# A change to a kernel

A Trainium2 kernel in raw Bass. Each change is traced through the code before it is run; then its result is given, and at the end why.

## The inputs

From the reference program:

~~~python
kernel_name = 'mk_xattn_seq_d4_seqx_r4_6b86f1'
~~~

The reference program's inputs, by name, type and shape:

~~~text
x: float32 [4, 512, 256]
ctx_1024: float32 [4, 512, 256]
mask_BxS2_ik0: int32 [4, 512]
L0_xattn_W_Q: float32 [1024, 256]
L0_xattn_b_Q: float32 [1024]
L0_xattn_W_K: float32 [1024, 256]
L0_xattn_b_K: float32 [1024]
L0_xattn_W_V: float32 [1024, 256]
L0_xattn_b_V: float32 [1024]
L0_xattn_W_O: float32 [256, 1024]
L0_xattn_b_O: float32 [256]
L1_xattn_Wt: float32 [256, 256]
L1_xattn_bt: float32 [256]
L1_xattn_Wv: float32 [256, 256]
L1_xattn_bv: float32 [256]
L1_xattn_Wg: float32 [256, 512]
L1_xattn_bg: float32 [256]
L1_xattn_gamma: float32 [256]
L1_xattn_beta: float32 [256]
L2_xattn_Wq: float32 [256, 256]
L2_xattn_bq: float32 [256]
L2_xattn_Wk: float32 [256, 256]
L2_xattn_bk: float32 [256]
L2_xattn_Wv: float32 [256, 256]
L2_xattn_bv: float32 [256]
L2_xattn_Wo: float32 [256, 256]
L2_xattn_bo: float32 [256]
L3_xattn_swq: float32 [256, 256]
L3_xattn_sbq: float32 [256]
L3_xattn_swk: float32 [256, 256]
L3_xattn_sbk: float32 [256]
L3_xattn_swv: float32 [256, 256]
L3_xattn_sbv: float32 [256]
L3_xattn_swo: float32 [256, 256]
L3_xattn_sbo: float32 [256]
L3_xattn_cwq: float32 [256, 256]
L3_xattn_cbq: float32 [256]
L3_xattn_cwk: float32 [256, 256]
L3_xattn_cbk: float32 [256]
L3_xattn_cwv: float32 [256, 256]
L3_xattn_cbv: float32 [256]
L3_xattn_cwo: float32 [256, 256]
L3_xattn_cbo: float32 [256]
L3_xattn_w1: float32 [256, 1024]
L3_xattn_b1: float32 [1024]
L3_xattn_w2: float32 [1024, 256]
L3_xattn_b2: float32 [256]
L3_xattn_g1: float32 [256]
L3_xattn_be1: float32 [256]
L3_xattn_g2: float32 [256]
L3_xattn_be2: float32 [256]
L3_xattn_g3: float32 [256]
L3_xattn_be3: float32 [256]
~~~

## The kernel

This version passes the check below. Parts that the changes do not touch are left out, as marked.

~~~python
from contextlib import ExitStack
import concourse.bass as bass
from concourse import mybir
ALU = mybir.AluOpType
ACT = mybir.ActivationFunctionType
F32 = mybir.dt.float32
F32R = mybir.dt.float32r
BF16 = mybir.dt.bfloat16
I32 = mybir.dt.int32
AX = mybir.AxisListType
B, S, D = 4, 512, 256
P = 128
NT = S // P
DT = D // P
# ... lines 15 to 18 left out
DH = D // H
# ... lines 20 to 26 left out
CAUSAL, BANDED, FULL = range(3)
# ... lines 28 to 41 left out
def offsets(parts):
    at, out = 0, {}
# ... lines 44 to 69 left out
        kt, u = divmod(i, 2)
# ... lines 71 to 89 left out
def attention_jobs(a):
    jobs = [(a, "A", 0, qt, u) for qt in range(NT) for u in pieces(a, "A", qt)]
    for g in range(GROUPS):
        jobs += [(a,) + step for step in group_steps(a, g) if step[0] in "ABT"]
    return jobs
def plan_jobs():
    jobs = [("V0", 3), ("QK0", 0)]
    for p in range(PAIRS):
        jobs += [("QK0", p + 1)] if p + 1 < PAIRS else []
# ... lines 99 to 105 stand in the diff
    jobs += [("F1", j) for j in range(FT // 2)] + [("F2", j) for j in range(2)]
    pads = -len(jobs) % SLOTS
    at = jobs.index(("OC", 0))
    jobs[at:at] = [("pad", n) for n in range(pads)]
    return jobs
JOBS = plan_jobs()
JOB = {name: n for n, name in enumerate(JOBS)}
ROUNDS = len(JOBS) // SLOTS
# ... lines 114 to 120 stand in the diff
def build(nc, io, out):
    with ExitStack() as ctx:
        def sb(name, shape, dt=F32):
            return ctx.enter_context(nc.sbuf_tensor(name, shape, dt))
        def sem(name):
            return ctx.enter_context(nc.semaphore(name))
        ring = ctx.enter_context(nc.psum_tensor("ring", [P, SLOTS, 2, 512], F32))
        obank = ctx.enter_context(nc.psum_tensor("obank", [P, 2, 512], F32))
        def overlay(name, at, shape, dt=F32R):
            return nc.alloc_sbuf_tensor_at(name, shape, dt, offset=at)
# ... lines 131 to 135 left out
        q_all = overlay("q_all", at_qk, [P, GROUPS, 2, S])
# ... lines 137 to 141 left out
        w_sq = {n: sb("w_" + n, [P, DT, D]) for n in ("q2", "k2", "v2", "sq", "sk", "sv", "cq", "ck", "cv")}
# ... lines 143 to 146 left out
        tri = sb("tri", [P, P])
        ones = sb("ones", [P, P])
# ... lines 149 to 175 left out
        k_full = region_e[:, 0:1024].rearrange("p (t k) -> p t k", t=DT)
        q_full = region_e[:, 1024:2048].rearrange("p (t k) -> p t k", t=DT)
        k_parts_2 = overlay("k_parts_2", at_e + 2 * 4 * 2048, [P, 2, DT, S])
        k_parts_3 = overlay("k_parts_3", at_e + 3 * 4 * 2048, [P, 2, DT, S])
        q_parts = overlay("q_parts", at_q, [P, 2, DT, S])
# ... lines 181 to 185 left out
        v2 = region_d[:, 0:1024].rearrange("p (t n) -> p t n", t=NT)
# ... lines 187 to 194 left out
        k_cross = sb("k_cross", [P, DT, S])
# ... lines 196 to 221 left out
        spread = sb("spread", [P, DT, P])
        km = sb("km", [P, NT])
        degen = sb("degen", [P, NT])
        mean_o = sb("mean_o", [P, D])
        def col(name, t=0):
            return cols[:, COL[name] + t:COL[name] + t + 1]
# ... lines 228 to 250 left out
        spread_ready = sem("spread_ready")
        agree_max = sem("agree_max")
        rank_zeroed = sem("rank_zeroed")
        rank_ready = sem("rank_ready")
        text_bias = sem("text_bias")
        gate_product = sem("gate_product")
# ... lines 257 to 262 stand in the diff
        k_hi_ready = sem("k_hi_ready")
        keys_scaled = sem("keys_scaled")
        k_cross_high = sem("k_cross_high")
        q_half = sem("q_half")
        x_half = sem("x_half")
        q_full_ready = sem("q_full_ready")
        q_hi_ready = sem("q_hi_ready")
        q_stacked = [sem(f"q_stacked{g}") for g in range(GROUPS)]
        k_stacked = [sem(f"k_stacked{g}") for g in range(GROUPS)]
        tiles_reset = sem("tiles_reset")
        q_preset = sem("q_preset")
        mcol_ready = sem("mcol_ready")
        heads_ready = sem("heads_ready")
        heads0_ready = sem("heads0_ready")
        var_ready = sem("var_ready")
# ... lines 278 to 282 left out
        def slot(name):
            return ring[:, JOB[name] % SLOTS, :, :]
        def filled_by(name, b):
            return filled[JOB[name] % SLOTS], FIRST_ROUNDS + b * ROUNDS + JOB[name] // SLOTS + 1
        def drained_by(name, b):
            return drained[JOB[name] % SLOTS], FIRST_ROUNDS + b * ROUNDS + JOB[name] // SLOTS + 2
        def free_for(name, b):
            return drained[JOB[name] % SLOTS], FIRST_ROUNDS + b * ROUNDS + JOB[name] // SLOTS + 1
        def ends_fill(name):
            return filled[JOB[name] % SLOTS], 1
        def ends_drain(name):
            return drained[JOB[name] % SLOTS], 1
# ... lines 295 to 309 left out
        def _(sp):
            def load(dst, src, name):
                sp.dma_start(dst, src).then_inc(k_loaded[name], 16)
# ... lines 313 to 318 left out
            def load_mask(b):
                load(mask_i, io["mask"][b:b + 1, :].broadcast_to([P, S]), "mask")
            def stack_k(a, b, g, strips):
                for strip, part in strips:
                    for i in range(2):
                        at = 4 * DH * i + DH * strip
                        sp.dma_start(k_tiles[g][at:at + DH, :, :].bitcast(F32),
                                     k_parts_of[a][32 * g + DH * i:32 * g + DH * (i + 1), part, :, :].bitcast(F32)).then_inc(k_stacked[g], 16)
            def stack_q(a, b, g, strips):
                for strip, part in strips:
                    for i in range(2):
                        at = 4 * DH * i + DH * strip
                        sp.dma_start(q_tiles[g][at:at + DH, :, :].bitcast(F32),
                                     q_parts[32 * g + DH * i:32 * g + DH * (i + 1), part, :, :].bitcast(F32)).then_inc(q_stacked[g], 16)
            def stack(a, b):
                k_high, k_low, q_strips = ((0, 0), (3, 0)), ((1, 1),), ((0, 0), (1, 0), (3, 1))
                sp.wait_ge(*((k_hi_ready, (b + 1) * DT) if a == BANDED else drained_by(K_JOB[a], b)))
                if a == CAUSAL:
                    sp.wait_ge(tiles_reset, b * TILES_RESET + TILES_RESET)
                elif a == FULL:
                    sp.wait_ge(k_cross_high, b + 1)
                    sp.wait_ge(k_split, b * 2 + 2)
                    for g in range(GROUPS):
# ... lines 342 to 347 stand in the diff
                    for g in range(2, GROUPS):
                        stack_q(a, b, g, q_strips)
                    return
                else:
                    sp.wait_ge(*filled_by((a - 1, "B", GROUPS - 1, NT - 1, pieces(a - 1, "B", NT - 1)[-1]), b))
                    sp.wait_ge(q_preset, b * 2 * GROUPS + a * GROUPS)
                if a == BANDED:
                    stack_k(a, b, 0, k_high)
                    sp.wait_ge(*drained_by(K_JOB[a], b))
                    stack_k(a, b, 0, k_low)
                    sp.wait_ge(*drained_by(Q_JOB[a], b))
                    stack_q(a, b, 0, q_strips[2:])
                    stack_k(a, b, 1, k_high + k_low)
                    stack_q(a, b, 1, q_strips[2:])
                    for g in (2, 3):
                        stack_k(a, b, g, k_high + k_low)
                        stack_q(a, b, g, q_strips)
                    return
# ... lines 366 to 371 stand in the diff
                for g in (2, 3):
                    stack_q(a, b, g, q_strips)
            load_ctx(0)
            load(wv0, io["wv0"].rearrange("(t p) n -> p t n", p=P), "wv0")
            for n in ("t", "gt"):
                load(w_l1[n][:, :, :], io["w1_" + n].rearrange("(t p) n -> p t n", p=P), "lt")
# ... lines 378 to 384 left out
            for names, a, s in ((("q2", "k2", "v2"), CAUSAL, "l2"), (("sq", "sk", "sv"), BANDED, "ls"),
# ... lines 386 to 389 left out
            for b in range(B):
                sp.wait_ge(*filled_by(("V0", 3), b))
                if b:
                    sp.wait_ge(stored, b * 16)
                load(wo0, io["wo0"].rearrange("(t p) n -> p t n", p=P), "wo0")
                sp.wait_ge(exp0_done, (b + 1) * UNITS0)
                load(w_om, io["w_om"].rearrange("(t p) n -> p t n", p=P), "om")
                stack(CAUSAL, b)
                for j in range(2):
                    sp.wait_ge(*filled_by(("O0", j), b))
                load(wv0, io["wv0"].rearrange("(t p) n -> p t n", p=P), "wv0")
                stack(BANDED, b)
                sp.wait_ge(*filled_by(("KC",), b))
                sp.wait_ge(*filled_by(("VC", 0), b))
                sp.wait_ge(*filled_by(("VC", 1), b))
                sp.wait_ge(pooled_ready, b + 1)
                load_ctx((b + 1) % B)
                stack(FULL, b)
                sp.wait_ge(*filled_by((FULL, "B", GROUPS - 1, NT - 1, 1), b))
                sp.wait_ge(pv_done, b * PV_ITER + UNITS0 + 3 * UNITS - 1)
                load(w_f1, io["w_f1"].rearrange("(t p) n -> p t n", p=P), "ff")
                sp.wait_ge(pv_done, b * PV_ITER + UNITS0 + 3 * UNITS)
# ... lines 412 to 415 left out
                sp.wait_ge(out_drained, (b + 1) * OUT_ITER)
                load_mask((b + 1) % B)
                if b + 1 < B:
                    for j in range(FT // 2):
                        sp.wait_ge(*filled_by(("F1", j), b))
                    load_act(b + 1)
                    sp.wait_ge(norm_ready, (b + 1) * 5)
                    load_x(b + 1)
                sp.wait_ge(resid_ready, (b + 1) * 5)
                sp.dma_start(out[b].rearrange("(t p) d -> p t d", p=P), nat_x[:, :, :]).then_inc(stored, 16)
            sp.wait_ge(stored, B * 16)
        @block.gpsimd
        def _(pool):
            pool.memset(ones[:, :], 1.0).then_inc(setup_pool, 1)
# ... lines 430 to 435 left out
            pool.tensor_tensor(row("b2n"), row("b2n"), row("b2"), ALU.add).then_inc(setup_pool, 1)
            pool.tensor_tensor(row("b1n"), row("b1n"), row("cbo"), ALU.add).then_inc(setup_pool, 1)
            pool.wait_ge(setup_pool, 6)
            pool.wait_ge(k_loaded["ls"], 64)
            pool.tensor_scalar(w_sq["sk"][:, :, :], w_sq["sk"][:, :, :], DH ** -0.5, None, ALU.mult).then_inc(keys_scaled, 1)
            def wide_row(name):
                return row(name).broadcast_to([P, NT, D])
            with pool.Fori(0, B) as b:
                links = [0]
                def link(ins):
                    links[0] += 1
                    ins.then_inc(pool_link, 1)
                    pool.wait_ge(pool_link, b * POOL_LINKS + links[0])
                def put_ones(v):
                    one = ones[:, 0:NT * H].rearrange("p (t h) -> p t h", t=NT)
                    pool.tensor_tensor(v[:, :, :, DH], one, one, ALU.mult).then_inc(ones_ready, 1)
                def split_k(a):
                    if a == FULL:
                        pool.wait_ge(*drained_by(("KC",), b))
                        pool.wait_ge(k_cross_high, b + 1)
                        pool.tensor_tensor(q_parts[:, 1, :, :], k_cross[:, :, :], q_parts[:, 0, :, :], ALU.subtract).then_inc(k_split, 1)
                        return
                    pool.wait_ge(*drained_by(K_JOB[a], b))
                    pool.tensor_tensor(k_parts_of[a][:, 1, :, :], k_full, k_parts_of[a][:, 0, :, :], ALU.subtract).then_inc(k_split, 1)
                def reset_tiles():
                    pool.wait_ge(out_drained, b * OUT_ITER + PAIRS)
                    zeros = zero[:, 0:1].unsqueeze(2).broadcast_to([P, 4, S])
                    for h in range(2):
                        pool.tensor_tensor(q_all[:, 2 * h:2 * h + 2, :, :].rearrange("p g u q -> p (g u) q"), zeros, zeros, ALU.mult)\
                            .then_inc(tiles_reset, 1)
                    rows_of_k = cb("keyrows", S).unsqueeze(1).broadcast_to([P, 4, S])
                    pool.tensor_tensor(k_tiles_a[:, :, :], rows_of_k, zeros, ALU.add).then_inc(tiles_reset, 1)
                    for j in range(2):
                        pool.wait_ge(*filled_by(("O0", j), b))
                    pool.tensor_tensor(k_tiles_b[:, :, :], rows_of_k, zeros, ALU.add).then_inc(tiles_reset, 1)
                def preset_q(a):
                    table = slopes if a == BANDED else zero
                    for g in range(GROUPS):
# ... lines 474 to 476 left out
                        at = 2 * g if a == BANDED else 0
                        pool.tensor_tensor(q_tiles[g], table[:, at:at + 2].unsqueeze(2).broadcast_to([P, 2, S]),
                                           zero[:, 0:2].unsqueeze(2).broadcast_to([P, 2, S]), ALU.add).then_inc(q_preset, 1)
                pool.wait_ge(k_loaded["x"], b * 16 + 16)
                pool.tensor_tensor(x_nat[:, :, :], x_nat[:, :, :], wide_row("bo0"), ALU.add).then_inc(resid0_ready, 1)
                pool.wait_ge(*filled_by(("S0", PAIRS - 2, NT - 1), b))
                row32 = ident[:, 32:33]
                for out_of, n, table in ((0, S, ones[:, 0:1].broadcast_to([P, S])), (S, D, zero[:, 0:1].broadcast_to([P, D])),
                                         (S + D, D, row("bg").squeeze(1))):
# ... lines 486 to 491 stand in the diff
                    pool.tensor_tensor(nat_x[:, :, :], nat_x[:, :, :], wide_row(beta), ALU.add).then_inc(resid_ready, 1)
                pool.wait_ge(*filled_by((CAUSAL, "T", 0), b))
                residual(0, "ga1", "be1")
                pool.wait_ge(out_drained, b * OUT_ITER + PAIRS + 1)
                for name in (("cnt",), ("meanO",)):
                    pool.wait_ge(*drained_by(name, b))
                link(pool.tensor_tensor(nat_y[:, :, :], mean_o[:, :].unsqueeze(1).broadcast_to([P, NT, D]),
                                        degen[:, :].unsqueeze(2).broadcast_to([P, NT, D]), ALU.mult))
                pool.tensor_tensor(nat_y[:, :, :], nat_y[:, :, :], wide_row("bo2"), ALU.add).then_inc(base_ready, 1)
                preset_q(BANDED)
# ... lines 502 to 504 left out
                put_ones(v_of[BANDED])
                pool.wait_ge(norm_ready, b * 5 + 2)
                pool.tensor_tensor(nat_x[:, :, :], nat_n[:, :, :], wide_row("sbo"), ALU.add).then_inc(resid_ready, 1)
# ... lines 508 to 513 left out
        def _(act):
# ... lines 515 to 530 left out
            with act.Fori(0, B) as b:
                links = [0]
                def link(ins):
                    links[0] += 1
                    ins.then_inc(act_link, 1)
                    act.wait_ge(act_link, b * ACT_LINKS + links[0])
                def drain_qk(p):
# ... lines 538 to 540 left out
                    act.activation(qk0[:, p % 2, 1, :], src[:, 1, :], ACT.Identity, bias=col("bk0", p))\
                        .then_inc(*ends_drain(("QK0", p)))
                drain_qk(0)
                for p in range(PAIRS):
                    if p + 1 < PAIRS:
                        drain_qk(p + 1)
                    for kt in range(NT):
                        n = NT * p + kt
                        act.wait_ge(*drained_by(("S0", p, kt), b))
# ... lines 550 to 555 left out
                def drain_k(name, a, i, func):
                    act.wait_ge(*filled_by(name, b))
                    for dst in (k_parts_of[a][:, 0, :, :], k_full):
                        for t in range(DT):
                            ins = act.activation(dst[:, t, :], slot(name)[:, t, :], func, bias=kcol[:, i, t:t + 1], scale=DH ** -0.5)
                    ins.then_inc(*ends_drain(name))
                def high_q(n, bias):
                    name = Q_JOB[n]
                    for t in range(DT):
                        act.wait_ge(*((q_half, b * 3 + n + 1) if t == 0 else filled_by(name, b)))
                        act.activation(q_parts[:, 0, t, :], slot(name)[:, t, :], ACT.Identity if n else ACT.Relu, bias=col(bias, t)).then_inc(q_hi_ready, 1)
                def stack_q(a):
                    def strip(g, at, part):
                        for i in range(2):
                            row_of = 4 * DH * i + DH * at
                            act.dma_start(q_tiles[g][row_of:row_of + DH, :, :].bitcast(F32),
                                          q_parts[32 * g + DH * i:32 * g + DH * (i + 1), part, :, :].bitcast(F32)).then_inc(q_stacked[g], 16)
                    if a == CAUSAL:
                        act.wait_ge(tiles_reset, (b + 1) * TILES_RESET)
                    else:
# ... lines 576 to 582 stand in the diff
                    src = slot(("X", n))
                    for t in range(DT):
                        if gamma is None:
                            ins = act.activation(act_t[:, t, :], src[:, t, :], ACT.Copy)
                        else:
                            ins = act.activation(act_t[:, t, :], src[:, t, :], ACT.Identity, bias=col(beta, t), scale=col(gamma, t))
                        if t == 0:
                            ins.then_inc(x_half, 1)
                    ins.then_inc(*ends_drain(("X", n)))
                def rsqrt(n, sign, scale=1.0, eps=True):
                    act.wait_ge(var_ready, b * 5 + n + 1)
                    if eps:
                        link(act.activation(lnv[:, :], mv[:, :, 1], ACT.Ln, bias=epsc[:, 0:1]))
                    else:
                        link(act.activation(lnv[:, :], std1[:, :], ACT.Ln, scale=scale))
                    act.activation(std[:, :], lnv[:, :], ACT.Exp, scale=0.5 * sign).then_inc(rstd_ready, 1)
                act.wait_ge(pv_done, b * PV_ITER + UNITS0 - 2)
                drain_k(("K2",), CAUSAL, 0, ACT.Relu)
                act.wait_ge(*filled_by(("vpT",), b))
                act.activation(spread[:, :, :], slot(("vpT",))[:, 0, 0:D].rearrange("p (t n) -> p t n", t=DT), ACT.Copy)\
                    .then_inc(*ends_drain(("vpT",)))
# ... lines 604 to 606 left out
                act.activation(rank_l[0:1, :], slot(("agree",))[0:1, 0, :], ACT.Exp, bias=one_sum[0:1, 1:2], scale=2.0,
                               accum_out=one_sum[0:1, 2:3]).then_inc(*ends_drain(("agree",)))
                for j in range(2):
                    act.wait_ge(*filled_by(("gate", j), b))
                    act.activation(nat_n[:, 2 * j:2 * j + 2, :], slot(("gate", j))[:, :, D:2 * D], ACT.Sigmoid).then_inc(gate_ready, 1)
                def drain_v2(j):
                    act.wait_ge(*filled_by(("V2", j), b))
                    act.activation(v2[:, 2 * j:2 * j + 2, :], slot(("V2", j))[:, :, 0:D], ACT.Relu).then_inc(*ends_drain(("V2", j)))
# ... lines 615 to 620 left out
                def maxima_rows(a, g):
# ... lines 622 to 626 left out
                    ins.then_inc(*ends_drain((a, "T", g)))
                def exponentials(a, g, kt, u):
# ... lines 629 to 632 left out
                    if wide(a, "B", kt):
                        act.activation(e16[:, n % 4, :, 0:nq].rearrange("p (u i) q -> p i u q", u=2),
                                       slot((a, "B", g, kt, u))[:, :, 0:2 * nq].rearrange("p i (u q) -> p i u q", u=2), ACT.Exp)\
                            .then_inc(*ends_drain((a, "B", g, kt, u)))
                        return
                    act.activation(e16[:, n % 4, 2 * u:2 * u + 2, 0:nq], slot((a, "B", g, kt, u))[:, :, 0:nq], ACT.Exp)\
                        .then_inc(*ends_drain((a, "B", g, kt, u)))
                def high_k_cross():
                    for g in range(GROUPS):
                        act.wait_ge(q_stacked[g], (b * 3 + BANDED + 1) * 96)
                    act.wait_ge(*drained_by(("KC",), b))
                    for t in range(DT):
                        ins = act.activation(q_parts[:, 0, t, :], k_cross[:, t, :], ACT.Copy)
                    ins.then_inc(k_cross_high, 1)
                def attention(a):
                    for g in range(GROUPS):
                        for kind, *which in group_steps(a, g):
                            if kind == "T":
                                maxima_rows(a, *which)
                            if (a, kind) == (BANDED, "T") and which[0] == 2:
                                high_k_cross()
                            if kind == "B":
                                if which == [0, 2 if a == CAUSAL else 3, 0]:
                                    for k in range(1, GROUPS):
                                        act.wait_ge(k_stacked[k], (b * 3 + a + 1) * 96)
                                exponentials(a, *which)
                high_q(0, "bq2")
                stack_q(CAUSAL)
                attention(CAUSAL)
                rsqrt(1, +1, scale=D / (D - 1), eps=False)
                drain_x(2)
                act.wait_ge(*filled_by(("KS",), b))
                for t in range(DT):
                    act.activation(k_parts_of[BANDED][:, 0, t, :], slot(("KS",))[:, t, :], ACT.Identity, bias=kcol[:, 1, t:t + 1]).then_inc(k_hi_ready, 1)
                high_q(1, "sbq")
                stack_q(BANDED)
                attention(BANDED)
# ... lines 670 to 674 left out
                stack_q(FULL)
# ... lines 676 to 678 left out
                for j in range(FT // 2):
                    act.wait_ge(*filled_by(("F1", j), b))
                    for i in range(2):
                        ins = act.activation(hid[:, 2 * j + i, :], slot(("F1", j))[:, i, :], ACT.Gelu, bias=col("b1", 2 * j + i))
                    ins.then_inc(*ends_drain(("F1", j)))
# ... lines 684 to 687 left out
        def _(dve):
# ... lines 689 to 693 left out
            dve.tensor_copy(tri[:, :], c[:, CST["tri"]:CST["tri"] + P]).then_inc(setup_dve, 1)
# ... lines 695 to 697 left out
            def drain_v0(t, fill, at):
                dve.wait_ge(*fill)
                dve.tensor_tensor(v0[t], ring[:, at, :, :].rearrange("p a n -> p (a n)"),
                                  row("bv0", 4).rearrange("p a n -> p (a n)"), ALU.add).then_inc(drained[at], 1)
            def mask_and_mean(n, link):
# ... lines 703 to 710 left out
                dve.tensor_scalar(pooled[:, :], small[:, 0:2], 1.0 / S, None, ALU.mult).then_inc(pooled_ready, 1)
                dve.wait_ge(pooled_ready, n + 1)
                dve.tensor_copy(spread[:, :, :], pooled[:, :].unsqueeze(2).broadcast_to([P, DT, P])).then_inc(spread_ready, 1)
            dve.wait_ge(k_loaded["small"], 32)
            dve.tensor_copy(spread[:, :, :], cols[:, COL["bt"]:COL["bt"] + DT].unsqueeze(2).broadcast_to([P, DT, P])).then_inc(text_bias, 1)
# ... lines 716 to 725 left out
            dve.tensor_tensor(row("bg").squeeze(1), obank[:, 0, D:2 * D], row("bg").squeeze(1), ALU.add).then_inc(gate_weights, 1)
            mask_and_mean(0, first_link)
            assert first_links[0] == FIRST_LINKS, first_links
            with dve.Fori(0, B) as b:
                links = [0]
                def link(ins):
                    links[0] += 1
                    ins.then_inc(dve_link, 1)
                    dve.wait_ge(dve_link, FIRST_LINKS + b * DVE_LINKS + links[0])
# ... lines 735 to 741 left out
                dve.wait_ge(*drained_by(("V0", 3), b))
                def scale_v(n):
# ... lines 744 to 748 left out
                    dve.tensor_tensor(vs0[:, n % 4, :, :], v0[kt][:, 2 * DK0 * p:2 * DK0 * (p + 1)].rearrange("p (h c) -> p h c", h=2),
                                      rs0[:, n, :].unsqueeze(2).broadcast_to([P, 2, DK0]), ALU.mult).then_inc(vs_ready, 1)
# ... lines 751 to 753 left out
                for n in range(UNITS0):
# ... lines 755 to 763 left out
                    ins.then_inc(*ends_drain(("S0", p, kt)))
# ... lines 765 to 769 left out
                dve.tensor_tensor(vp_b[:, :], slot(("vp",))[:, 0, 0:D], row("bv1").squeeze(1), ALU.add).then_inc(*ends_drain(("vp",)))
# ... lines 771 to 774 left out
                def drain_v(name, bias, dst):
                    for j in range(2):
# ... lines 777 to 780 left out
                        ins.then_inc(*ends_drain((name, j)))
# ... lines 782 to 806 left out
                def drain_o0(j):
                    dve.wait_ge(*filled_by(("O0", j), b))
                    dve.scalar_tensor_tensor(out=nat_x[:, 2 * j:2 * j + 2, :], in0=slot(("O0", j))[:, :, 0:D], scalar=nanfix[:, 3:4],
                                             in1=x_nat[:, 2 * j:2 * j + 2, :], op0=ALU.add, op1=ALU.add)\
                        .then_inc(*ends_drain(("O0", j)))
                def mask_v(t):
                    dve.tensor_scalar(v_of[CAUSAL][:, t, :, 0:DH], v2[:, t, :].rearrange("p (h c) -> p h c", h=H),
                                      km[:, t:t + 1], None, ALU.mult)
                    dve.tensor_scalar(v_of[CAUSAL][:, t, :, DH], ones[:, 0:H],
                                      km[:, t:t + 1], None, ALU.mult).then_inc(vmask_ready, 1)
# ... lines 817 to 820 left out
                dve.tensor_copy(u_b[:, :], slot(("uv",))[:, 0, 0:D]).then_inc(*ends_drain(("uv",)))
                drain_o0(1)
                dve.wait_ge(*filled_by(("agree",), b))
                link(dve.tensor_reduce(one_sum[0:1, 0:1], slot(("agree",))[0:1, 0, :], AX.X, ALU.max))
                dve.tensor_scalar(one_sum[0:1, 1:2], one_sum[0:1, 0:1], -2.0, None, ALU.mult).then_inc(agree_max, 1)
                dve.wait_ge(*drained_by(("agree",), b))
                dve.wait_ge(rank_zeroed, (b + 1) * 3)
                link(dve.reciprocal(one_sum[0:1, 3:4], one_sum[0:1, 2:3]))
                dve.tensor_scalar(rank_r[0:1, :], region_q[0:1, 1024:1024 + 2 * D], one_sum[0:1, 3:4], None, ALU.mult).then_inc(rank_ready, 1)
                def weighted(j):
                    part = slice(2 * j, 2 * j + 2)
                    dve.wait_ge(gate_ready, b * 2 + j + 1)
                    dve.tensor_tensor(nat_y[:, part, :], slot(("gate", j))[:, :, 0:D], nat_n[:, part, :], ALU.mult)\
                        .then_inc(*ends_drain(("gate", j)))
                def fused(j):
                    part = slice(2 * j, 2 * j + 2)
                    dve.wait_ge(*drained_by(("gate", j), b))
                    return dve.tensor_tensor(nat_y[:, part, :], nat_y[:, part, :], nat_x[:, part, :], ALU.add)
                weighted(0)
                link(fused(0))
                weighted(1)
                moments(0)
                link(fused(1))
# ... lines 844 to 860 stand in the diff
                        dve.wait_ge(q_hi_ready, (b * 3 + n) * DT + t + 1)
                        ins = dve.scalar_tensor_tensor(out=q_parts[:, 1, t, :], in0=slot(name)[:, t, :], scalar=col(bias, t),
                                                       in1=q_parts[:, 0, t, :], op0=ALU.add, op1=ALU.subtract)
                    ins.then_inc(*ends_drain(name))
                def maxima(a, g, qt, u):
                    _, nk = seen(a, qt)
                    name = (a, "A", g, qt, u)
                    dve.wait_ge(*filled_by(name, b))
                    if wide(a, "A", qt):
                        dve.tensor_reduce(nmax[:, qt, :].rearrange("p (u i) -> p i u", u=2),
                                          slot(name)[:, :, 0:2 * nk].rearrange("p i (u k) -> p i u k", u=2), AX.X, ALU.max, negate=True)\
                            .then_inc(*ends_drain(name))
                        return
                    dve.tensor_reduce(nmax[:, qt, 2 * u:2 * u + 2], slot(name)[:, :, 0:nk], AX.X, ALU.max, negate=True)\
                        .then_inc(*ends_drain(name))
                def maxima_cols(a, g):
                    high, low = (mcol[:, g % 2, :, :, i:i + 65:64] for i in (32, 33))
                    top = nmax[:, :, :].rearrange("p t (u i) -> p t u i", u=2)
                    dve.wait_ge(*drained_by((a, "A", g, NT - 1, pieces(a, "A", NT - 1)[-1]), b))
                    link(dve.tensor_copy(high, top))
                    dve.tensor_tensor(low, top, high, ALU.subtract).then_inc(mcol_ready, 1)
                    dve.wait_ge(mcol_ready, b * 12 + a * GROUPS + g + 1)
                def head_out(a, g):
# ... lines 884 to 894 left out
                    link(dve.reciprocal(rsum[:, :], sums))
                    half = DH * (g % 2)
                    ins = dve.tensor_tensor(o_pack[:, :].rearrange("p (c r) -> p c r", r=32)[:, :, half:half + DH], turned[:, :, 0:DH],
                                            rsum[:, :].unsqueeze(2).broadcast_to([P, S // 32, DH]), ALU.mult)
                    if g % 2:
                        link(ins)
                        ins = dve.transpose(oT[:, g // 2, :], o_pack[:, :])
                    ins.then_inc(out_drained, 1)
                def attention(a):
                    for qt in range(NT):
                        for u in pieces(a, "A", qt):
                            maxima(a, 0, qt, u)
# ... lines 907 to 909 left out
                            if kind == "A":
                                maxima(a, *which)
                            if kind == "M":
                                maxima_cols(a, *which)
                            if kind == "H":
                                head_out(a, *which)
# ... lines 916 to 924 stand in the diff
                dve.wait_ge(resid_ready, b * 5 + 1)
                dve.wait_ge(base_ready, b + 1)
                for j in range(2):
                    dve.wait_ge(*filled_by(("O2", j), b))
                    part = slice(2 * j, 2 * j + 2)
                    dve.tensor_tensor(nat_y[:, part, :], slot(("O2", j))[:, :, 0:D], nat_y[:, part, :], ALU.add)\
                        .then_inc(*ends_drain(("O2", j)))
                    if j:
                        moments(0)
                    dve.wait_ge(*drained_by(("O2", j), b))
                    link(dve.scalar_tensor_tensor(out=nat_y[:, part, :], in0=nat_y[:, part, :], scalar=0.0, in1=nat_x[:, part, :],
                                                  op0=ALU.max, op1=ALU.add))
# ... lines 937 to 939 left out
                def drain_out(name, resid):
                    for j in range(2):
                        part = slice(2 * j, 2 * j + 2)
                        dve.wait_ge(*filled_by((name, j), b))
                        dve.tensor_tensor(nat_y[:, part, :], slot((name, j))[:, :, 0:D], resid[:, part, :], ALU.add)\
                            .then_inc(*ends_drain((name, j)))
                    for j in range(2):
                        dve.wait_ge(*drained_by((name, j), b))
# ... lines 948 to 952 left out
                ins.then_inc(*ends_drain(("KS",)))
                drain_q(1, ("QS",), "sbq")
                drain_v("VS", "sbv", lambda t: v_of[BANDED][:, t, :, 0:DH])
# ... lines 956 to 958 left out
                ins.then_inc(*ends_drain(("KC",)))
# ... lines 960 to 978 left out
        def _(pe):
# ... lines 980 to 1001 left out
            with pe.Fori(0, B) as b:
                order = [0]
                def start(name):
                    assert JOBS[order[0]] == name, (JOBS[order[0]], name)
                    order[0] += 1
                    pe.wait_ge(*free_for(name, b))
                    return slot(name)
                def keep_warm(n):
                    for _ in range(n):
                        pe.matmul(obank[:, 0, :], cb("ident", P), cb("keyrows", S), start=True, stop=True)
                def project(name, w, src, tiles):
                    dst = start(name)
                    for i, m in enumerate(tiles):
                        for t in range(DT):
                            ins = pe.matmul(dst[:, i, :], w[:, t, m * P:(m + 1) * P], src[:, t, :], start=(t == 0), stop=(t == DT - 1))
                        if name in Q_JOB.values() and i == 0:
                            ins.then_inc(q_half, 1)
                    ins.then_inc(*ends_fill(name))
                def project_x(n, name, w, tiles):
                    dst = start(name)
                    pe.wait_ge(x_half, b * 5 + n + 1)
                    for t in range(DT):
                        if t == 1:
                            pe.wait_ge(*drained_by(("X", n), b))
                        for i, m in enumerate(tiles):
                            ins = pe.matmul(dst[:, i, :], w[:, t, m * P:(m + 1) * P], act_t[:, t, :], start=(t == 0), stop=(t == DT - 1))
                            if name in Q_JOB.values() and (t, i) == (DT - 1, 0):
                                ins.then_inc(q_half, 1)
                    ins.then_inc(*ends_fill(name))
                def project_nat(name, w, src):
                    for j in range(2):
# ... lines 1033 to 1037 left out
                        ins.then_inc(*ends_fill((name, j)))
                def values0_of(t):
                    values_of_context(start(("V0", t)), t).then_inc(*ends_fill(("V0", t)))
                values0_of(3)
                def qk(p):
# ... lines 1043 to 1046 left out
                    ins.then_inc(*ends_fill(("QK0", p)))
                def scores0(p, kt):
                    name = ("S0", p, kt)
                    dst = start(name)
                    if kt == 0:
                        pe.wait_ge(*drained_by(("QK0", p), b))
# ... lines 1053 to 1055 left out
                    ins.then_inc(*ends_fill(name))
# ... lines 1057 to 1078 left out
                def turn(n, src):
# ... lines 1080 to 1089 left out
                    ins.then_inc(*ends_fill(("X", n)))
# ... lines 1091 to 1096 left out
                ins.then_inc(*ends_fill(("vp",)))
# ... lines 1098 to 1102 left out
                pe.wait_ge(*drained_by(("vp",), b))
                for t in range(DT):
                    ins = pe.transpose(dst[:, 0, t * P:(t + 1) * P], vp_b[:, t * P:(t + 1) * P], ident[:, :])
                ins.then_inc(*ends_fill(("vpT",)))
                pe.wait_ge(out_drained, b * OUT_ITER + PAIRS)
                pe.wait_ge(k_loaded["wo0"], b * 16 + 16)
                def out_project0(j):
# ... lines 1110 to 1114 left out
                    ins.then_inc(*ends_fill(("O0", j)))
                def values2(j):
# ... lines 1117 to 1122 left out
                    ins.then_inc(*ends_fill(("V2", j)))
                def gate(j):
                    dst = start(("gate", j))
                    for i in range(2):
                        m = 2 * j + i
                        for t in range(DT):
                            pe.matmul(dst[:, i, D:2 * D], act_t[:, t, m * P:(m + 1) * P], w_l1["gt"][:, t, :], start=(t == 0), stop=False,
                                      skip_group_check=True)
                def spread_gate(j):
# ... lines 1132 to 1135 left out
                    ins.then_inc(*ends_fill(("gate", j)))
                out_project0(0)
                dst = start(("uv",))
                pe.wait_ge(*drained_by(("vpT",), b))
# ... lines 1140 to 1146 left out
                ins.then_inc(*ends_fill(("uv",)))
                out_project0(1)
                for j in range(2):
                    pe.wait_ge(*drained_by(("O0", j), b))
                turn(0, nat_x)
                dst = start(("agree",))
                pe.wait_ge(*drained_by(("uv",), b))
                pe.matmul(dst[:, 0, :], vision[0:1, DT, :], ones[0:1, 0:1].broadcast_to([1, S]), start=True, stop=False)
                pe.wait_ge(x_half, b * 5 + 1)
                for t in range(DT):
                    if t:
                        pe.wait_ge(*drained_by(("X", 0), b))
                    ins = pe.matmul(dst[:, 0, :], vision[:, t, :], act_t[:, t, :], start=False, stop=(t == DT - 1))
                ins.then_inc(*ends_fill(("agree",)))
                pe.wait_ge(gate_weights, 3)
                gate(0)
                gate(1)
                pe.wait_ge(rank_ready, b + 1)
                spread_gate(0)
                spread_gate(1)
                values2(0)
# ... lines 1168 to 1195 stand in the diff
                ins.then_inc(*ends_fill(("meanO",)))
                def mask_heads(dst, n, table, part, cols):
                    for half in range(2):
                        for i in range(2):
                            own = slice(64 * i, 64 * i + 64)
                            mask = cb(table, cols.stop - cols.start, own, at=half * part + cols.start).unsqueeze(1).broadcast_to(
                                [64, n, cols.stop - cols.start])
                            ins = pe.matmul(dst(i), cb("halves", P, own, at=half * P), mask, start=False, stop=(half == 1),
                                            skip_group_check=(n == 2))
                    return ins
                def scores(dst, stationary, moving, n, us, a):
                    for at, u in enumerate(us):
                        for i in range(2):
                            own = slice(64 * i, 64 * i + 64)
                            ins = pe.matmul(dst[:, i, at * n:(at + 1) * n], stationary(own, u), moving(own, u),
                                            start=(at == 0), stop=(a == FULL), skip_group_check=(len(us) == 2))
                    return ins
                def pass_a(a, g, qt, u):
                    name = (a, "A", g, qt, u)
                    dst = start(name)
                    if qt == 0 and u == 0:
# ... lines 1217 to 1227 left out
                    ins.then_inc(*ends_fill(name))
                def pass_b(a, g, kt, u):
                    name = (a, "B", g, kt, u)
                    dst = start(name)
                    if (kt, u) == (0, 0):
                        pe.wait_ge(*drained_by((a, "T", g), b))
# ... lines 1234 to 1242 left out
                    ins.then_inc(*ends_fill(name))
                def values(a, g, kt):
# ... lines 1245 to 1249 left out
                    first, second = ((a, "B", g, kt, pieces(a, "B", kt)[at]) for at in (0, -1))
                    pe.wait_ge(*drained_by(second, b))
                    if JOB[first] % SLOTS != JOB[second] % SLOTS:
                        pe.wait_ge(*drained_by(first, b))
                    for s, h in enumerate(heads_of(g)):
                        ins = pe.matmul(obank[32 * s:32 * s + 32, (PAIRS + o) % 2, q0:q0 + nq], v_of[a][:, kt, h, :], e16[:, n % 4, s, 0:nq],
                                        start=(kt == 0), stop=(kt == NT - 1), skip_group_check=(a != FULL))
                    ins.then_inc(pv_done, 1)
                def turn_maxima(a, g):
                    name = (a, "T", g)
                    dst = start(name)
                    pe.wait_ge(mcol_ready, b * 12 + a * GROUPS + g + 1)
                    turned = dst[:, 0, :].bitcast(BF16)
                    for u in range(2):
                        for t in range(NT):
                            ins = pe.transpose(turned[:, u * S + t * P:u * S + (t + 1) * P], mcol[:, g % 2, t, u, :], cb("ident", P))
# ... lines 1266 to 1278 stand in the diff
                    for g in range(GROUPS):
                        for kind, *which in group_steps(a, g):
                            if kind == "fill":
                                keep_warm(*which)
                            elif kind in "ABTV":
                                {"A": pass_a, "B": pass_b, "T": turn_maxima, "V": values}[kind](a, *which)
                def out_heads(a, name):
                    dst = [start((name, j)) for j in range(2)]
                    for t in range(PACKS):
                        pe.wait_ge(out_drained, b * OUT_ITER + PAIRS + a * GROUPS + 2 * t + 2)
                        for j in range(2):
# ... lines 1290 to 1293 left out
                            if t == PACKS - 1:
                                ins.then_inc(*ends_fill((name, j)))
                attention(CAUSAL)
                out_heads(CAUSAL, "O2")
# ... lines 1298 to 1307 left out
                pe.wait_ge(*drained_by(("KS",), b))
# ... lines 1309 to 1319 left out
                while JOBS[order[0]][0] == "pad":
                    name = JOBS[order[0]]
                    start(name)
                    pe.nop().then_inc(*ends_fill(name))
                    pe.nop().then_inc(*ends_drain(name))
# ... lines 1325 to 1332 left out
                for t in range(FT):
                    if t % 2 == 0:
                        pe.wait_ge(*drained_by(("F1", t // 2), b))
                    for j in range(2):
# ... lines 1337 to 1339 left out
                        if t == FT - 1:
                            ins.then_inc(*ends_fill(("F2", j)))
# ... lines 1342 to 1349 left out
def constants():
    import numpy as np
    c = np.zeros((P, NCONST), np.float32)
    def put(name, table, at=0):
# ... lines 1354 to 1378 left out
    for i in range(2):
        at = 64 * i + 32
# ... lines 1381 to 1436 left out
~~~

## The check

Each version is built for the chip and then run in the instruction-level simulator with its race detector on. The run must end, and the outputs must be finite and agree with the reference within bounds. A version can fail by a data race, a semaphore race, a deadlock, NaN or inf, wrong values, a read of memory that it has not written, or a refusal by the build. The simulator fills memory that was never written with NaN and refuses most reads of bytes that still belong to an earlier tile. The race detector takes semaphore waits and drains, with what follows from them, as order. Queue order serves between TensorE's matmuls and transposes, except in the row-tile case below; on another engine it does not order a compute instruction's write after an earlier compute instruction's read, whatever the distance. It also counts as data races, when nothing orders them, two engines on one PSUM bank and 32-partition quadrant, reads included; two matmuls from different row tiles of one tiling mode into one bank and quadrant; and two Pool instructions in which different Q7 cores both read or both write the same 16 partitions, the cores being counted from each operand's start partition. A wait on an engine's compute instruction covers its earlier compute instructions. Most reads of SBUF or PSUM bytes last written under another tensor's name are refused, padding included.

## Change 1, to the kernel above

~~~diff
--- before.py
+++ after.py
@@ -99,7 +99,7 @@
         jobs += [("S0", p, kt) for kt in range(NT)]
     jobs += [("vp",), ("K2",), ("vpT",), ("O0", 0), ("uv",), ("O0", 1)]
     jobs += [("X", 0), ("agree",), ("gate", 0), ("gate", 1), ("V2", 0), ("V2", 1)]
-    jobs += [("X", 1), ("ksum",), ("Q2",), ("cnt",), ("meanV",), ("meanO",)]
+    jobs += [("X", 1), ("ksum",), ("Q2",), ("cnt",), ("meanO",)]
     jobs += attention_jobs(CAUSAL) + [("O2", j) for j in range(2)] + [("VC", j) for j in range(2)] + [("X", 2), ("KS",), ("QS",)] + [("VS", j) for j in range(2)] + [("KC",)]
     jobs += attention_jobs(BANDED) + [("OS", j) for j in range(2)] + [("V0", 0), ("X", 3), ("QC",), ("V0", 1)]
     jobs += attention_jobs(FULL) + [("OC", j) for j in range(2)] + [("V0", 2), ("X", 4)]
@@ -114,7 +114,7 @@
 AHEAD = 3
 FIRST_ROUNDS = AHEAD // SLOTS
 FIRST_LINKS = 6
-DVE_LINKS = 98
+DVE_LINKS = 99
 ACT_LINKS = 5
 POOL_LINKS = 5
 HOLDS = UNITS0 + 5 + 3 * GROUPS
@@ -257,6 +257,8 @@
         gate_weights = sem("gate_weights")
         gate_ready = sem("gate_ready")
         km_ready = sem("km_ready")
+        keys_summed = sem("keys_summed")
+        values_summed = sem("values_summed")
         vmask_ready = sem("vmask_ready")
         ones_ready = sem("ones_ready")
         k_split = sem("k_split")
@@ -342,6 +344,8 @@
                         sp.wait_ge(*filled_by((BANDED, "B", g, NT - 1, pieces(BANDED, "B", NT - 1)[-1]), b))
                         stack_k(a, b, g, k_high + k_low)
                     sp.wait_ge(q_preset, b * 2 * GROUPS + a * GROUPS)
+                    sp.wait_ge(q_hi_ready, (b * 3 + a + 1) * DT)
+                    stack_q(a, b, 0, q_strips[1:2])
                     sp.wait_ge(*drained_by(Q_JOB[a], b))
                     for g in range(2):
                         stack_q(a, b, g, q_strips[2:])
@@ -366,6 +370,8 @@
                 sp.wait_ge(k_split, b * 2 + 1)
                 for g in range(GROUPS):
                     stack_k(a, b, g, k_high + k_low)
+                sp.wait_ge(q_hi_ready, (b * 3 + a + 1) * DT)
+                stack_q(a, b, 0, q_strips[1:2])
                 sp.wait_ge(*drained_by(Q_JOB[a], b))
                 for g in (0, 1):
                     stack_q(a, b, g, q_strips[2:])
@@ -486,6 +492,10 @@
                     pool.tensor_tensor(region_q[:, out_of:out_of + n], table, row32.broadcast_to([P, n]), ALU.mult).then_inc(rank_zeroed, 1)
                 reset_tiles()
                 split_k(CAUSAL)
+                pool.tensor_tensor(k_cross[:, 0, :], k_full[:, 0, :], k_full[:, 1, :], ALU.add).then_inc(keys_summed, 1)
+                for j in range(2):
+                    pool.wait_ge(*drained_by(("V2", j), b))
+                    pool.tensor_tensor(k_cross[:, 1, j * D:(j + 1) * D], v2[:, 2 * j, :], v2[:, 2 * j + 1, :], ALU.add).then_inc(values_summed, 1)
                 def residual(n, gamma, beta):
                     pool.wait_ge(norm_ready, b * 5 + n + 1)
                     link(pool.tensor_tensor(nat_x[:, :, :], nat_n[:, :, :], wide_row(gamma), ALU.mult))
@@ -576,7 +586,7 @@
                         act.wait_ge(q_preset, b * 2 * GROUPS + a * GROUPS)
                     act.wait_ge(q_hi_ready, (b * 3 + a + 1) * DT)
                     for g in (0, 1):
-                        for at in (0, 1):
+                        for at in (0,) if g == 0 and a != BANDED else (0, 1):
                             strip(g, at, 0)
                 def drain_x(n, gamma=None, beta=None):
                     act.wait_ge(*filled_by(("X", n), b))
@@ -844,17 +854,19 @@
                 moments(1)
                 norm(0)
                 dve.wait_ge(*filled_by(("ksum",), b))
-                dve.tensor_scalar(km[:, :], slot(("ksum",))[:, 0, 0:NT], 0.0, None, ALU.is_gt).then_inc(*ends_drain(("ksum",)))
-                dve.wait_ge(*drained_by(("ksum",), b))
+                link(dve.tensor_scalar(km[:, :], slot(("ksum",))[:, 0, 0:NT], 0.0, None, ALU.is_gt))
+                dve.tensor_scalar(spread[:, :, :], slot(("ksum",))[:, 1, 0:DT].unsqueeze(2).broadcast_to([P, DT, P]), 1.0 / S, None, ALU.mult)\
+                    .then_inc(*ends_drain(("ksum",)))
                 for j in range(2):
                     dve.wait_ge(*drained_by(("V2", j), b))
                 for t in range(NT):
                     mask_v(t)
                 def drain_q_relu(name, bias):
                     for t in range(DT):
-                        dve.wait_ge(q_hi_ready, b * 3 * DT + t + 1)
+                        dve.wait_ge(*((q_half, b * 3 + 1) if t == 0 else filled_by(name, b)))
                         dve.tensor_scalar(q_full[:, t, :], slot(name)[:, t, :], col(bias, t), 0.0, ALU.add, ALU.max).then_inc(q_full_ready, 1)
                     dve.wait_ge(q_full_ready, (b + 1) * DT)
+                    dve.wait_ge(q_hi_ready, b * 3 * DT + DT)
                     dve.tensor_tensor(q_parts[:, 1, :, :], q_full, q_parts[:, 0, :, :], ALU.subtract).then_inc(*ends_drain(name))
                 def drain_q(n, name, bias):
                     for t in range(DT):
@@ -916,9 +928,6 @@
                 drain_q_relu(("Q2",), "bq2")
                 dve.wait_ge(*filled_by(("cnt",), b))
                 dve.tensor_scalar(degen[:, :], slot(("cnt",))[:, 0, 0:NT], 0.5, None, ALU.is_lt).then_inc(*ends_drain(("cnt",)))
-                dve.wait_ge(*filled_by(("meanV",), b))
-                dve.tensor_scalar(spread[:, :, :], slot(("meanV",))[:, 0, 0:DT].unsqueeze(2).broadcast_to([P, DT, P]), 1.0 / S, None, ALU.mult)\
-                    .then_inc(*ends_drain(("meanV",)))
                 dve.wait_ge(*filled_by(("meanO",), b))
                 dve.tensor_copy(mean_o[:, :], slot(("meanO",))[:, 0, 0:D]).then_inc(*ends_drain(("meanO",)))
                 attention(CAUSAL)
@@ -1168,28 +1177,24 @@
                 values2(1)
                 turn(1, nat_n)
                 dst = start(("ksum",))
-                pe.wait_ge(*drained_by(("K2",), b))
+                pe.wait_ge(keys_summed, b + 1)
                 for kt in range(NT):
-                    for i in range(DT):
-                        ins = pe.matmul(dst[:, 0, kt:kt + 1], k_full[:, i, kt * P:(kt + 1) * P], ones[:, 0:1],
-                                        start=(i == 0), stop=(i == DT - 1))
+                    pe.matmul(dst[:, 0, kt:kt + 1], k_cross[:, 0, kt * P:(kt + 1) * P], ones[:, 0:1], start=True, stop=True)
+                pe.wait_ge(values_summed, (b + 1) * 2)
+                for i in range(DT):
+                    for j in range(2):
+                        ins = pe.matmul(dst[:, 1, i:i + 1], k_cross[:, 1, j * D + i * P:j * D + (i + 1) * P], ones[:, 0:1],
+                                        start=(j == 0), stop=(j == 1))
                 ins.then_inc(*ends_fill(("ksum",)))
                 project_x(1, ("Q2",), w_sq["q2"], range(DT))
                 dst = start(("cnt",))
                 pe.wait_ge(*drained_by(("ksum",), b))
-                for qt in range(NT):
-                    for kt in range(qt + 1):
-                        ins = pe.matmul(dst[:, 0, qt:qt + 1], (tri if kt == qt else ones)[:, :], km[:, kt:kt + 1],
-                                        start=(kt == 0), stop=(kt == qt))
+                pe.matmul(dst[:, 0, 0:NT], tri[:, :], km[:, :], start=True, stop=False, skip_group_check=True)
+                for kt in range(NT - 1):
+                    ins = pe.matmul(dst[:, 0, kt + 1:NT], ones[:, :], km[:, kt:kt + 1].broadcast_to([P, NT - 1 - kt]),
+                                    start=False, stop=(kt == NT - 2), skip_group_check=True)
                 ins.then_inc(*ends_fill(("cnt",)))
-                dst = start(("meanV",))
-                pe.wait_ge(vmask_ready, (b + 1) * NT)
-                for i in range(DT):
-                    for kt in range(NT):
-                        ins = pe.matmul(dst[:, 0, i:i + 1], v2[:, kt, i * P:(i + 1) * P], ones[:, 0:1], start=(kt == 0), stop=(kt == NT - 1))
-                ins.then_inc(*ends_fill(("meanV",)))
                 dst = start(("meanO",))
-                pe.wait_ge(*drained_by(("meanV",), b))
                 pe.wait_ge(k_loaded["om"], b * 16 + 16)
                 for t in range(DT):
                     ins = pe.matmul(dst[:, 0, 0:D], spread[:, t, :], w_om[:, t, :], start=(t == 0), stop=(t == DT - 1))
@@ -1266,13 +1271,15 @@
                     ins.then_inc(*ends_fill(name))
                 def attention(a):
                     if a == CAUSAL:
-                        keep_warm(6)
+                        keep_warm(10)
                     for qt in range(NT):
                         for u in pieces(a, "A", qt):
                             pass_a(a, 0, qt, u)
                             if a == FULL:
                                 keep_warm(2)
                     keep_warm(3)
+                    if a == CAUSAL:
+                        pe.wait_ge(vmask_ready, (b + 1) * NT)
                     if a == BANDED:
                         pe.wait_ge(*drained_by(("VS", 1), b))
                         pe.wait_ge(ones_ready, b * 2 + 2)
~~~

### Trace

1. The hunks in order.
- `plan_jobs`: job `("meanV",)` is removed; ring slots of later jobs shift by one, and `pads` is recomputed.
- `DVE_LINKS` goes from 98 to 99.
- New semaphores `keys_summed`, `values_summed`.
- SP `stack(FULL)` and `stack(CAUSAL)`: a wait on `q_hi_ready`, then strip 1 of `q_tiles[0]`, counted on `q_stacked[0]`.
- Pool: sums of `k_full` and `v2` go into `k_cross[:, 0, :]` and `k_cross[:, 1, :]`.
- ACT `stack_q`: strip 1 of group 0 is dropped unless `a == BANDED`.
- DVE ksum drain: `km` is linked, and `spread` is written from `slot(("ksum",))[:, 1, 0:DT]`.
- DVE `drain_q_relu`: the per-`t` wait on `q_hi_ready` becomes `q_half` or `filled_by`, with one late `q_hi_ready` wait.
- DVE meanV drain is removed.
- PE: ksum and cnt are rewritten, the meanV block is removed, and meanO loses its wait on `drained_by(("meanV",))`.
- PE `attention`: `keep_warm(10)`, and the `vmask_ready` wait moves here.

2. `drain_q_relu` and slot `Q2`. The ring is `[P, SLOTS, 2, 512]` fp32, so `slot(name)[:, t, :]` is 512 fp32, one whole 2 KiB bank, on all 128 partitions. PE fills it in `project_x(1, ("Q2",), ...)`. The loop runs (t, i) = (0,0), (0,1), (1,0), (1,1). `q_half` is incremented at `(t, i) == (DT - 1, 0)`, which finishes bank 0. The last matmul increments `filled`.

3. The readers of that slot at b = 0.
- ACT `high_q(0, "bq2")`, t = 0: waits `q_half >= b*3 + n + 1 = 1`, reads `slot(name)[:, 0, :]`, then increments `q_hi_ready` to 1.
- ACT t = 1: waits `filled_by(Q2)`, reads bank 1, and increments `q_hi_ready` to 2.
- DVE before the change: waited `q_hi_ready >= t + 1`, so its read of bank t followed ACT's read of bank t.
- DVE after the change, t = 0: waits `(q_half, b*3 + 1)` = 1, the same condition as ACT, then reads `slot(name)[:, 0, :]` in `dve.tensor_scalar(q_full[:, t, :], ...)`.
- DVE t = 1: waits `filled_by(name, b)`, again the same condition as ACT, and reads bank 1.

4. Does anything else order the two reads? The new `dve.wait_ge(q_hi_ready, b*3*DT + DT)` stands after both DVE reads, so it orders only the subtraction. Before `drain_q_relu`, the DVE waits on ACT are `drained_by(("V2", j))`, `gate_ready` and the like; ACT issues those instructions before `high_q(0, ...)`, so they do not cover it. In the other direction, `high_q` waits only on `q_half` and `filled`, both incremented by PE. PE's matmuls for Q2 precede both reads and cannot depend on the DVE read of their own result. Lines 615 to 620 and 916 onward are partly left out. An ACT wait there on `q_full_ready` would have deadlocked the passing version, where the DVE read waited on `q_hi_ready`. A DVE wait there on `q_hi_ready` would have made the old per-`t` waits pointless, and none is printed. So ScalarE and VectorE read one PSUM bank on the same quadrants with no order. The Trainium skill, page "PSUM — Partial Sum Buffer", states that two engines on one bank and quadrant collide, a read against a read included. The check counts exactly this as a data race. It occurs at b = 0 on both banks and again on every later trip (`q_half` 4, 7, 10).

5. The SP and ACT strips. For CAUSAL and FULL, group 0 previously got strips 0 and 1 from ACT and strip 3 from SP: 3 strips × 2 DMAs × 16 = 96. Now ACT gives strip 0 (32), and SP gives `q_strips[1:2]` = (1, 0) (32) and (3, 1) (32), again 96. BANDED keeps `(0, 1)` on ACT and gains no SP copy. The SP wait is `(b*3 + a + 1)*DT`: 2 for CAUSAL at b = 0, 6 for FULL, and 24 for FULL at b = 3, which equals the 12 × 2 increments in total. SP has already waited on `tiles_reset` or `q_preset` for the destination. For FULL, SP issued the `stack_k` copies before `high_q` overwrites the parts, and that order is not touched by the change. The counts hold.

6. DVE links. One `link` is added on `km`, and the removed meanV drain had none: 98 + 1 = 99, equal to the constant. The link replaces `drained_by(("ksum",))` as the order between the `km` write and `mask_v`. The `spread` write comes after it and now ends the drain, so PE's `drained_by(("ksum",))` before cnt covers both `km` and `spread`. That wait also replaces the removed `drained_by(("meanV",))` for meanO's read of `spread`, since meanO follows cnt on PE.

7. The earlier `spread` write. The previous writer is ACT at `vpT`, and the reader is PE's uv job, after `drained_by(("vpT",))`. DVE now writes after `filled_by(("ksum",))`, a later PE instruction, which covers uv. The write is therefore ordered.

8. Pool writes to `k_cross`.
- `split_k(CAUSAL)` waits on the drain of the K2 job, so `k_full` is written before the first sum.
- `v2` halves are waited on through `drained_by(("V2", j))`.
- All operands are SBUF tensors starting at partition 0, so each core keeps its own 16 partitions.
- The new writes cover `[:, 0, 0:512]`, `[:, 1, 0:256]` and `[:, 1, 256:512]` under the name `k_cross`, before PE's waits `keys_summed >= b+1` and `values_summed >= (b+1)*2`.
- For b ≥ 1, the previous trip's `split_k(FULL)` read on Pool and ACT's `high_k_cross` read precede `out_drained >= b*OUT_ITER + PAIRS`, which `reset_tiles` waits on, through SP's `k_split` wait and the FULL attention.
- DVE's later KC drain into `k_cross` follows `filled_by` waits on PE jobs after ksum.

9. Deadlock? Pool's sums wait on the K2 and V2 drains by ACT. `residual(0, ...)` comes later and waits on `(CAUSAL, "T", 0)`. PE's ksum waits on the two new semaphores, after `values2(1)`. The place of `drain_v2` in ACT's order is left out. DVE already waited on those drains before Q2's drain, and no cycle shows in the printed lines.

10. Values.
- ksum bank 0: single-matmul groups per column; a `start=True` clears bits only, so the data of earlier columns stays.
- ksum bank 1: for i = 0, j = 0 and 1 read columns 0:128 and 256:384; for i = 1, columns 128:256 and 384:512. These sum all four tiles of `v2`.
- cnt: `tri` times `km` into columns 0:4 sets the bits. Then kt = 0, 1, 2 add `ones` times `km[:, kt]` to columns 1:4, 2:4 and 3:4, which is the old sum.

11. The removed `vmask_ready` wait. It moves ahead of the `"V"` steps of CAUSAL, which are the PE readers of `v_of[CAUSAL]`, so that read remains covered. `keep_warm(10)` writes the same `obank[:, 0, :]` at the same place as the earlier six. `pads` keeps `len(JOBS)` a multiple of `SLOTS`.

12. Weighing. The counts, links, new Pool writes and rewritten sums close on printed lines. The unordered ScalarE and VectorE reads of the Q2 banks in steps 3 and 4 do not close, are independent of schedule, and are met in the first trip. The forecast is a data race, a PSUM bank conflict on `slot(("Q2",))`.

Verdict before the run: it fails with a data race (chance of passing: 4 in 100).

### Result

The version failed with a data race.

~~~text
PsumBankConflict: PSUM bank conflict (core 0): Activation READ(ring) and the earlier DVE READ(ring) both use PSUM bank 2, partitions 0-31, and nothing orders them: the earlier instruction is DVE instruction #289 and engine Activation is only synchronized with DVE instructions through #278.
Prior Instruction I-2353 : DVE TensorScalarPtr wait:S[q_half]>=R[DVE_tmp_2350] out=[dt.float32@region_e_set+1024:[[8192, 128], [1, 512]]] in=[dt.float32@ring_set+1024:[[3072, 128], [1, 512]], dt.float32@cols_set+18:[[50, 128], [1, 1]], 0] op0=AluOpType.add reverse0=False op1=AluOpType.max reverse1=False apply_transpose=False is_tensor_scalar_addr=False is_scalar_tensor_tensor=False is_tensor_tensor_scan=False negate_second_output=False  update:S[q_full_ready]++1
Current Instruction I-1184 : ACT Activation wait:S[q_half]>=R[Activation_tmp_1181] out=[dt.float32r@q_parts_54_set:[[2048, 128], [1, 512]]] in=[dt.float32@ring_set+1024:[[3072, 128], [1, 512]], dt.float32@cols_set+18:[[50, 128], [1, 1]], 1, 0] func=ActivationFunctionType.Relu  update:S[q_hi_ready]++1
~~~

## Trying a fix

Steps 3 and 4 found this. DVE I-2353 (#289) and ACT I-1184 both read ring+1024, PSUM bank 2, under `q_half` waits alone; Activation is synchronized only through #278. Restoring the per-`t` `q_hi_ready` wait orders both Q2 banks and changes no other wait.

~~~diff
--- before.py
+++ after.py
@@ -864,5 +864,5 @@
                 def drain_q_relu(name, bias):
                     for t in range(DT):
-                        dve.wait_ge(*((q_half, b * 3 + 1) if t == 0 else filled_by(name, b)))
+                        dve.wait_ge(q_hi_ready, b * 3 * DT + t + 1)
                         dve.tensor_scalar(q_full[:, t, :], slot(name)[:, t, :], col(bias, t), 0.0, ALU.add, ALU.max).then_inc(q_full_ready, 1)
                     dve.wait_ge(q_full_ready, (b + 1) * DT)
~~~

ACT increments `q_hi_ready` once after reading each bank, so DVE now reads bank t behind it on every trip; the later wait for both is redundant but harmless. The line is the one that passed before, and no count changes. A second fault may remain in the Pool sums, the shifted slots or the moved strips, some of whose overlays and readers are left out, but the printed orders close, so passing is likely. Chance of passing: 84 in 100.

The patched version passed the check.

The run confirms that this order was the missing one and that the check meets no second fault (not run on a chip). The patch cures the race. It gives up the early VectorE read of each Q2 bank, which the change had put beside ScalarE's. For n = 0, `high_q` could instead wait on `q_full_ready` for `b * DT + t + 1`; that variant was not run. The other hunks passed together; none was tested alone.

## Why change 1 failed

The rule comes from the check's description and the Trainium skill, page "PSUM — Partial Sum Buffer": two engines on one bank and quadrant collide, reads included. Before the change, the per-`t` wait on `q_hi_ready` protected these lines: it placed each DVE read behind ACT's read of that bank.

The fault can matter on a chip: that page reports an error status and wrong data for overlapping ScalarE and VectorE reads (not run here).

The trace in hindsight. Steps 3 and 4 decided it, and they hold. The message shows the pair for `t == 0`; the conflict on the second bank and on later trips was not shown by a run. Step 1 is too broad on the ring slots: `pads` changes by one modulo `SLOTS`, so the shift ends at the pads and the jobs from `("OC", 0)` on keep their slots. Step 4 argued around left-out lines, and the message confirms that no wait there orders the pair. Steps 5, 8 and 9 rested partly on left-out lines: the order of `stack_k` against `high_q` for FULL, the chain through `out_drained`, and the place of `drain_v2`. Step 12 therefore says too much when it lets the counts and the new Pool writes close on printed lines. The patched version keeps those lines and passes, so in the simulator they hold. No second fault showed.

To carry over. When a wait is moved so that VectorE and ScalarE both wait only on the matmul's semaphore before reading its result, check whether they read the same PSUM bank and quadrant. Two accesses there from different engines, reads included, need an order; accesses to different banks or quadrants do not.
